# A change to a kernel

A Trainium2 kernel in raw Bass. Each change is traced through the code before it is run; then its result is given, and at the end why.

## The inputs

From the reference program:

~~~python
kernel_name = 'mk_macaron_d2_jaxref_r8_72b3ab'
~~~

The reference program's inputs, by name, type and shape:

~~~text
L0_attn_x: float32 [2, 1024, 256]
L0_attn_Wk: float32 [256, 256]
L0_attn_Wv: float32 [256, 256]
L0_attn_Wo: float32 [256, 256]
L0_attn_ln_gamma: float32 [256]
L0_attn_ln_beta: float32 [256]
L0_ffn_w_gate_router: float32 [8, 256]
L0_ffn_w_gate_proj: float32 [8, 96, 256]
L0_ffn_w_up_proj: float32 [8, 96, 256]
L0_ffn_w_down_proj: float32 [8, 256, 96]
L1_attn_wq_a: float32 [256, 64]
L1_attn_q_a_norm_w: float32 [64]
L1_attn_wq_b: float32 [64, 2048]
L1_attn_wkv_a: float32 [256, 128]
L1_attn_kv_a_norm_w: float32 [64]
L1_attn_wkv_b: float32 [64, 2048]
L1_attn_wo: float32 [1024, 256]
L1_ffn_gate_w: float32 [64, 256]
L1_ffn_w_gate: float32 [64, 176, 256]
L1_ffn_w_up: float32 [64, 176, 256]
L1_ffn_w_down: float32 [64, 256, 176]
L1_ffn_sh_gate: float32 [352, 256]
L1_ffn_sh_up: float32 [352, 256]
L1_ffn_sh_down: float32 [256, 352]
~~~

## The kernel

This version passes the check below. Parts that the changes do not touch are left out, as marked.

~~~python
from contextlib import ExitStack
import concourse.bass as bass
import numpy as np
from concourse import mybir
from concourse.alu_op_type import AluOpType as ALU
F32 = mybir.dt.float32
F32R = mybir.dt.float32r
BF16 = mybir.dt.bfloat16
U32 = mybir.dt.uint32
I32 = mybir.dt.int32
ACT = mybir.ActivationFunctionType
AX = mybir.AxisListType.X
P = 128
BATCH, SEQ, D = 2, 1024, 256
TOKENS = BATCH * SEQ
TILES = TOKENS // P
DK = D // P
GT = 4
GROUPS = TILES // GT
GW = GT * P
# ... lines 21 to 26 left out
HG = 8
NBG = BATCH * (H0 // HG)
STEP_SCALE = 2.0 / (MB * DH0)
E1, F1, K1, FS = 64, 176, 6, 352
# ... lines 31 to 36 left out
SHARED = [(0, 128), (128, 128), (256, 96)]
NH, NOPE, ROPE, RANK, VD = 16, 64, 64, 64, 64
SM_SCALE = (NOPE + ROPE) ** -0.5
KT_TILES = SEQ // P
class Steps:
    def __init__(self, eng, sem, base=0):
        self.eng, self.sem, self.base, self.n = eng, sem, base, 0
# ... lines 44 to 53 left out
def over_groups(eng, body):
    with eng.Fori(0, GROUPS - 1) as g:
        body(g, False)
    body(GROUPS - 1, True)
# ... lines 58 to 63 left out
def previous(par, nth):
    return nth if par else nth - 1
# ... lines 66 to 73 left out
class Core:
    def __init__(self, nc, ctx, io):
        self.nc, self.ctx, self.io = nc, ctx, io
        sb = lambda name, shape, dt=F32: ctx.enter_context(nc.sbuf_tensor(name, shape, dt))
        self.X = sb("X", [P, TILES, D])
# ... lines 79 to 84 left out
        self.cleared = ctx.enter_context(nc.semaphore("cleared"))
        self.scores = [ctx.enter_context(nc.psum_tensor(f"banks{i}", [P, 1024], F32)) for i in range(2)]
        self.bank = [self.scores[i // 2][:, (i % 2) * 512:(i % 2 + 1) * 512] for i in range(4)]
        self.bank += [ctx.enter_context(nc.psum_tensor(f"bank{i}", [P, 512], F32))[:, :] for i in range(4, 8)]
    def semaphores(self, ctx, prefix):
        own = []
        def over():
            self.nc.clear_and_free_semaphores(own)
            self.nc.all_engine_barrier()
        def sem(name):
            own.append(self.nc.alloc_semaphore(f"{prefix}_{name}"))
            return own[-1]
        ctx.callback(over)
# ... lines 98 to 104 stand in the diff
        self.stats = sb("ln_stats", [P, GT, 6])
        self.moments = sb("ln_moments", [P, GT, 2])
        self.std = sb("ln_std", [P, GT])
# ... lines 108 to 114 stand in the diff
        self.rstd_done = sem("ln_rstd_done")
        self.xn_done = sem("xn_done")
        self.turned = sem("xn_turned")
        self.xg_done = sem("xg_done")
        self.xt_done = sem("xt_done")
    def vector(self, dve, g, xn_free=None, par=0):
        for j in range(GT):
            dve.bn_stats(self.stats[:, j, :], self.src[:, GT * g + j, :]).then_inc(self.stats_done, 1)
# ... lines 123 to 134 left out
    def scalar_std(self, act, g):
        act.wait_ge(self.moments_done, GT * g + GT)
        act.activation(self.std[:, :], self.moments[:, :, 1], ACT.Sqrt,
                       bias=self.core.eps[:, 0:1]).then_inc(self.std_done, 1)
    def tensor(self, pe, g, banks_free=None, par=0):
        pe.wait_ge(self.xn_done, g + 1)
        for s, v in banks_free or []:
            pe.wait_ge(s, v)
        for k in range(DK):
            for j in range(GT):
                last = pe.transpose(self.core.bank[self.BANKS[k]][:, j * P:(j + 1) * P],
                                    self.xn[par][:, j, k * P:(k + 1) * P], self.core.ident[:, :])
        last.then_inc(self.turned, 1)
    def scalar_copies(self, act, g, xg_free=None):
        act.wait_ge(self.turned, g + 1)
# ... lines 150 to 165 left out
def load_stage(core):
    nc, io = core.nc, core.io
    with ExitStack() as ctx:
        loaded = core.semaphores(ctx, "load")("loaded")
        block = ctx.enter_context(nc.Block())
        @block.sync
        def _(sp):
            x = io["x"].rearrange("(t p) d -> p t d", p=P)
            for q in range(4):
                sp.dma_start(core.X[:, 4 * q:4 * q + 4, :], x[:, 4 * q:4 * q + 4, :]).then_inc(loaded, 16)
            sp.dma_start(core.ident[:, :], io["ident"]).then_inc(loaded, 16)
            sp.wait_ge(loaded, 80)
        @block.vector
        def _(dve):
            dve.memset(core.zero[:, :], 0.0)
            dve.memset(core.eps[:, 0:1], LN_EPS)
            dve.memset(core.eps[:, 1:2], RMS_EPS)
def clear_slots(core, sp):
    view = core.slots_x.rearrange("(e p j) d -> e p (j d)", p=P, j=CT)
    with sp.Fori(0, E1) as e:
        sp.dma_start(view[bass.ds(e, 1), :, :].rearrange("a p n -> (a p) n"), core.zero[:, :]).then_inc(core.cleared, 16)
def store_stage(core):
    nc = core.nc
    with ExitStack() as ctx:
        stored = core.semaphores(ctx, "store")("stored")
        block = ctx.enter_context(nc.Block())
        @block.sync
        def _(sp):
            out = core.io["out"].rearrange("(t p) d -> p t d", p=P)
            for q in range(4):
                sp.dma_start(out[:, 4 * q:4 * q + 4, :], core.X[:, 4 * q:4 * q + 4, :]).then_inc(stored, 16)
            sp.wait_ge(stored, 64)
def small_moe_stage(core, name, clear=False):
    nc, io, X, B = core.nc, core.io, core.X, core.bank
    FIRST, SECOND = 4, 8
    ROUTE = FIRST + SECOND
    with ExitStack() as ctx:
        sb = lambda n, shape, dt=F32: ctx.enter_context(nc.sbuf_tensor(f"{name}_{n}", shape, dt))
        two = lambda n, shape, dt=F32: [sb(f"{n}{i}", shape, dt) for i in range(2)]
        sem = core.semaphores(ctx, f"{name}")
        norm = Norm(core, ctx, name, sem, X, keep_xt=False)
        w_router = sb("w_router", [P, DK, E0])
# ... lines 208 to 212 left out
        iota = sb("iota", [P, E0])
# ... lines 214 to 224 left out
        weight = sb("weight", [P, GT, E0])
        halves = sb("halves", [P, GT, P])
        weight_t = sb("weight_t", [P, GW], F32R)
        silu = two("silu", [P, GW])
        hidden = two("hidden", [P, GW])
# ... lines 230 to 232 left out
        weights_in = sem("weights_in")
# ... lines 234 to 245 left out
        gate_up_mm = sem("gate_up_mm")
        spread_mm = sem("spread_mm")
        silu_done = sem("silu_done")
# ... lines 249 to 252 left out
        down_mm = sem("down_mm")
        added = sem("added")
        block = ctx.enter_context(nc.Block())
        @block.sync
        def _(sp):
            for dst, src in ((w_router, "l0_router"), (iota, "iota8"), (spread_f, "spread")):
                sp.dma_start(dst[:], io[src]).then_inc(small_in, 16)
            for i, src in enumerate(("l0_gate", "l0_up", "l0_down")):
                sp.dma_start(raw[i][:, :], io[src].rearrange("p k f -> p (k f)")).then_inc(weights_in, 16)
                sp.wait_ge(weights_in, 16 * i + 16)
            if clear:
                clear_slots(core, sp)
        @block.tensor
        def _(pe):
# ... lines 267 to 278 left out
            def gate_up(g, par, c):
# ... lines 280 to 282 left out
                for i in range(2):
                    bank = B[2 * (c % 2) + i][:, :]
                    for k in range(DK):
                        at = slice((k * C0 + c) * P, (k * C0 + c + 1) * P)
# ... lines 287 to 289 left out
                last.then_inc(gate_up_mm, 1)
# ... lines 291 to 296 left out
            def down(g, par, j):
                if j == 0:
                    pe.wait_ge(lo_done, C0 * g + C0)
                    pe.wait_ge(w_lo_done, 3)
                pe.wait_ge(added, GT * g + j + 1)
                for c in range(C0):
                    for n, (h, w) in enumerate(((hidden_hi, w_hi), (hidden_hi, w_lo), (hidden_lo, w_hi))):
                        last = pe.matmul(B[4][:, 0:D], h[par][:, c, j * P:(j + 1) * P], w[2][:, c * D:(c + 1) * D],
                                         start=(c == 0 and n == 0), stop=(c == C0 - 1 and n == 2))
                last.then_inc(down_mm, 1)
            def group(g, par, nth, last_group):
                first = isinstance(g, int) and g == 0
                for c in range(C0):
                    gate_up(g, par, c)
                    if c < GT and not first:
                        down(g - 1, 1 - par, c)
                    if c == 2 and not last_group:
                        norm.tensor(pe, g + 1, [(score_read, g + 1), (weight_done, g + 1)])
                    if c == 3 and not last_group:
                        scores(g + 1)
# ... lines 317 to 325 left out
        def _(act):
# ... lines 327 to 336 left out
            def group(g, par, nth, last_group):
                for c in range(C0):
# ... lines 339 to 343 left out
                    act.wait_ge(gate_up_mm, n + 1)
                    act.activation(silu[c % 2][:, :], B[2 * (c % 2)][:, :], ACT.Silu).then_inc(silu_done, 1)
                    act.wait_ge(weighted, n + 2)
                    act.copy(hidden_hi[par][:, c, :], hidden[c % 2][:, :]).then_inc(hi_done, 1)
# ... lines 348 to 361 left out
        def _(pool):
# ... lines 363 to 367 left out
            def group(g, par, nth, last_group):
                if not last_group:
                    split(g + 1, 1 - par)
# ... lines 371 to 377 left out
        def _(dve):
# ... lines 379 to 424 left out
            def add(g, j):
                t = GT * g + j
                dve.wait_ge(down_mm, t + 1)
                dve.tensor_tensor(X[:, t, :], B[4][:, 0:D], X[:, t, :], ALU.add).then_inc(added, 1)
            def group(g, par, nth, last_group):
                first = isinstance(g, int) and g == 0
# ... lines 431 to 461 left out
def ttt_project(core, keys, v_dram):
    nc, io, B = core.nc, core.io, core.bank
    with ExitStack() as ctx:
        sb = lambda n, shape, dt=F32: ctx.enter_context(nc.sbuf_tensor(f"ttt_{n}", shape, dt))
        sem = core.semaphores(ctx, "ttt")
        norm = Norm(core, ctx, "ttt", sem, core.X)
# ... lines 468 to 474 left out
        weights_in = sem("weights_in")
# ... lines 476 to 481 left out
        block = ctx.enter_context(nc.Block())
        @block.sync
        def _(sp):
            for dst, src in ((w_k, "ttt_k"), (w_k_rot, "ttt_k_rot"), (w_v, "ttt_v"), (cos, "cos_a"), (sin, "sin_a")):
                sp.dma_start(dst[:], io[src]).then_inc(weights_in, 16)
            sp.sem_inc(values_out, 16)
            out = v_dram.rearrange("(t p) d -> p t d", p=P)
            with sp.Fori(0, GROUPS) as g:
                sp.wait_ge(values_read, g + 2)
                sp.dma_start(out[:, bass.ds(GT * g, GT), :], values[:, :, :]).then_inc(values_out, 16)
            sp.wait_ge(values_out, 16 * GROUPS + 16)
        @block.tensor
        def _(pe):
            def group(g, last_group):
# ... lines 496 to 513 left out
            pe.wait_ge(weights_in, 80)
            over_groups(pe, group)
        @block.scalar
        def _(act):
            def group(g, last_group):
                if not last_group:
                    norm.scalar_std(act, g + 1)
                act.wait_ge(values_mm, g + 1)
                act.wait_ge(values_out, 16 * g + 16)
                for q in range(2):
                    last = act.copy(values[:, 2 * q:2 * q + 2, :],
                                    B[4 + q][:, :].rearrange("p (j d) -> p j d", d=D))
                last.then_inc(values_read, 1)
                if not last_group:
                    norm.scalar_copies(act, g + 1, [(values_mm, g + 1)])
# ... lines 529 to 533 left out
        def _(dve):
            def group(g, last_group):
                if not last_group:
                    norm.vector(dve, g + 1, [(norm.turned, g + 1)])
                at = bass.ds(GW * g, GW)
# ... lines 539 to 545 left out
                dve.tensor_tensor(keys[:, :, at], keys[:, :, at], turned_part[:, :, :], ALU.add).then_inc(keys_done, 1)
# ... lines 547 to 549 left out
            dve.wait_ge(weights_in, 80)
            over_groups(dve, group)
            dve.wait_ge(keys_done, GROUPS + 1)
def ttt_scan(core, keys, read, v_dram, z_dram):
    nc, io, B = core.nc, core.io, core.bank
# ... lines 555 to 557 left out
    with ExitStack() as ctx:
        sb = lambda n, shape, dt=F32: ctx.enter_context(nc.sbuf_tensor(f"scan_{n}", shape, dt))
        sem = core.semaphores(ctx, "scan")
# ... lines 561 to 568 left out
        turned = sem("turned")
# ... lines 570 to 575 left out
        block = ctx.enter_context(nc.Block())
# ... lines 577 to 580 left out
        def _(sp):
            sp.dma_start(mask[:, :], io["head_mask"]).then_inc(loaded, 16)
            sp.dma_start(start[:, :, :], io["w_start"].rearrange("p (b e) -> p b e", e=DH0)).then_inc(loaded, 16)
# ... lines 584 to 596 left out
        def _(dve):
            kv = keys[:, :, :].rearrange("p h (b s) -> p (h b) s", b=BATCH)
            def spread_keys(t, par):
                src = kv[:, :, bass.ds(MB * t, MB)].unsqueeze(2).to_broadcast([P, NBG, HG, MB])
                m = mask[:, :].unsqueeze(1).unsqueeze(3).to_broadcast([P, NBG, HG, MB])
                dve.tensor_tensor(k_fm[:, par, :, :].rearrange("p b (h s) -> p b h s", s=MB), src, m, ALU.mult).then_inc(spread, 1)
# ... lines 603 to 625 left out
        def _(pe):
            def turn(t, par):
# ... lines 628 to 631 left out
                last.then_inc(turned, 1)
# ... lines 633 to 651 left out
        def _(act):
            def step(t, par, final):
                act.wait_ge(turned, t + 1)
                act.activation(k_tm[:, par, :, :], B[2 + par][:, :].rearrange("p (b k) -> p b k", k=P),
                               ACT.Copy, scale=-STEP_SCALE).then_inc(k_tm_done, 1)
            over_pairs(act, STEPS0, step)
def ttt_output(core, z_dram):
    nc, io, X, B = core.nc, core.io, core.X, core.bank
    with ExitStack() as ctx:
        sb = lambda n, shape, dt=F32: ctx.enter_context(nc.sbuf_tensor(f"tout_{n}", shape, dt))
        sem = core.semaphores(ctx, "tout")
# ... lines 663 to 666 left out
        norm = Norm(core, ctx, "tout", sem, z, scale=gamma, shift=beta, keep_xt=False)
        loaded = sem("loaded")
        out_mm = sem("out_mm")
        added = sem("added")
        block = ctx.enter_context(nc.Block())
        @block.sync
        def _(sp):
            sp.dma_start(z[:, :, :], z_dram.rearrange("(t p) d -> p t d", p=P)).then_inc(loaded, 16)
            for dst, src in ((w_o, "ttt_o"), (gamma, "ttt_gamma"), (beta, "ttt_beta")):
                sp.dma_start(dst[:], io[src]).then_inc(loaded, 16)
        @block.tensor
        def _(pe):
            def group(g, last_group):
                pe.wait_ge(norm.xg_done, g + 1)
                pe.wait_ge(added, g + 1)
                for j in range(GT):
                    for k in range(DK):
                        last = pe.matmul(B[j // 2][:, (j % 2) * D:(j % 2 + 1) * D],
                                         norm.xg[:, k, j * P:(j + 1) * P], w_o[:, k, :],
                                         start=(k == 0), stop=(k == DK - 1))
                last.then_inc(out_mm, 1)
                if not last_group:
                    norm.tensor(pe, g + 1, norm.banks_read(g))
# ... lines 690 to 693 left out
        def _(act):
            def group(g, last_group):
                if not last_group:
                    norm.scalar_std(act, g + 1)
                    norm.scalar_copies(act, g + 1, [(out_mm, g + 1)])
            norm.scalar_std(act, 0)
            act.wait_ge(loaded, 64)
            norm.scalar_copies(act, 0)
            over_groups(act, group)
        @block.vector
        def _(dve):
            def group(g, last_group):
                if not last_group:
                    norm.vector(dve, g + 1, [(norm.turned, g + 1)])
                dve.wait_ge(out_mm, g + 1)
                for q in range(2):
                    rows = X[:, bass.ds(GT * g + 2 * q, 2), :]
                    last = dve.tensor_tensor(rows, rows, B[q][:, :].rearrange("p (j d) -> p j d", d=D), ALU.add)
                last.then_inc(added, 1)
            dve.sem_inc(added, 1)
            dve.wait_ge(loaded, 64)
            norm.vector(dve, 0)
            over_groups(dve, group)
def big_moe_stage(core, name, absorbed=None):
    nc = core.nc
# ... lines 719 to 741 stand in the diff
        ones = sb("ones", [P, P], BF16)
        score = sb("score", [P, GT, E1])
        top = sb("top", [P, GT, 1])
        total = sb("total", [P, GT, 1])
        inverse = sb("inverse", [P, GT, 1])
        best = sb("best", [P, GT, 8])
        best_at = sb("best_at", [P, GT, 8], U32)
        expert = sb("expert", [P, GT, K1])
        share = sb("share", [P, GT, K1])
        hot = sb("hot", [P, GT, K1, E1])
        taken = sb("taken", [P, GT, E1], BF16)
        before = sb("before", [P, E1])
        before_b = sb("before_b", [P, E1], BF16)
        group_sum = sb("group_sum", [P, E1])
        place = sb("place", [P, GT, K1])
# ... lines 757 to 764 stand in the diff
        routing = sem("routing")
        exp_done = sem("exp_done")
        place_mm = sem("place_mm")
        slots_done = sem("slots_done")
# ... lines 769 to 787 stand in the diff
                pe.wait_ge(norm.xt_done, g + 1)
                for j in range(GT):
                    for k in range(DK):
                        last = pe.matmul(B[6][:, j * E1:(j + 1) * E1], norm.xg[:, k, j * P:(j + 1) * P],
                                         w_router[:, k, :], start=(k == 0), stop=(k == DK - 1))
                last.then_inc(score_mm, 1)
            def places(g):
                pe.wait_ge(routing, ROUTE * g + FIRST)
                pe.wait_ge(carried, 2 * g + 1)
                for j in range(GT):
                    out = B[7][:, j * E1:(j + 1) * E1]
                    pe.matmul(out, earlier[:, :], taken[:, j, :], start=True, stop=False)
                    for i in range(j):
# ... lines 801 to 834 stand in the diff
        def _(act):
# ... lines 836 to 848 stand in the diff
            over_buffered_groups(act, group)
        @block.vector
        def _(dve):
            def route(g, par):
                s = Steps(dve, routing, ROUTE * g)
                dve.wait_ge(score_mm, g + 1)
# ... lines 855 to 869 left out
                s.then(dve.tensor_copy(expert[:, :, :], best_at[:, :, 0:K1]))
                s.then(dve.tensor_reduce(total[:, :, :], best[:, :, 0:K1], AX, ALU.add))
                s.then(dve.tensor_scalar(total[:, :, :], total[:, :, :], 1e-20, 2.0, ALU.add, ALU.mult))
                s.then(dve.reciprocal(inverse[:, :, :], total[:, :, :]))
                dve.tensor_tensor(share[:, :, :], best[:, :, 0:K1], inverse[:, :, :].to_broadcast([P, GT, K1]),
                                  ALU.mult)
                for j in range(GT):
                    last = dve.tensor_tensor(hot[:, j, :, :], iota[:, :].unsqueeze(1).to_broadcast([P, K1, E1]),
                                             expert[:, j, :].unsqueeze(2).to_broadcast([P, K1, E1]), ALU.is_equal)
                s.then(last)
                with nc.allow_low_precision("sums of ones"):
# ... lines 881 to 888 stand in the diff
                    last = dve.tensor_tensor(hot[:, j, :, :], hot[:, j, :, :], at, ALU.mult)
                s.then(last)
                s.then(dve.tensor_reduce(place[:, :, :], hot[:, :, :, :], AX, ALU.add))
                dve.scalar_tensor_tensor(slot_f[:, :, :], expert[:, :, :], float(CAP), place[:, :, :],
                                         ALU.mult, ALU.add)
                s.then(dve.tensor_scalar(late[:, :, :], place[:, :, :], float(CAP), None, ALU.is_ge))
                s.then(dve.scalar_tensor_tensor(slot_f[:, :, :], late[:, :, :], NOWHERE, slot_f[:, :, :],
                                                ALU.mult, ALU.add))
                s.then(dve.tensor_scalar(late[:, :, :], late[:, :, :], -1.0, 1.0, ALU.mult, ALU.add))
                s.then(dve.tensor_tensor(weight[:, bass.ds(GT * g, GT), :], share[:, :, :], late[:, :, :], ALU.mult))
                s.then(dve.tensor_copy(slot[:, bass.ds(GT * g, GT), :], slot_f[:, :, :]))
                s.then(dve.tensor_reduce(group_sum[:, :], taken[:, :, :].rearrange("p j e -> p e j"), AX, ALU.add))
                assert s.n == ROUTE
                dve.tensor_copy(slot_now[par][:, :].rearrange("p (j k) -> p j k", k=K1), slot_f[:, :, :]
                                ).then_inc(slots_done, 1)
# ... lines 904 to 940 stand in the diff
            pool.wait_ge(core.cleared, 16 * E1)
            def group(g, par, nth, last_group):
                pool.wait_ge(slots_done, g + 1)
                pool.sem_inc(begun, 1)
                for j in range(GT):
                    for k in range(K1):
                        at = slot_now[par][:, j * K1 + k:j * K1 + k + 1]
                        pool.indirect_dma_start(out=core.slots_x, out_offset=bass.IndirectOffsetOnAxis(ap=at, axis=0),
                                                in_=norm.xn[par][:, j, :], in_offset=None, bounds_check=SLOTS - 1,
                                                oob_is_err=False).then_inc(scattered[par], 16)
            over_buffered_groups(pool, group)
            for par in range(2):
                pool.wait_ge(scattered[par], 16 * GT * K1 * GROUPS // 2)
def big_moe_experts(core, name):
    nc, io, B = core.nc, core.io, core.bank
    W = 2 * FA + FBM
    with ExitStack() as ctx:
        sb = lambda n, shape, dt=F32: ctx.enter_context(nc.sbuf_tensor(f"{name}_e_{n}", shape, dt))
        two = lambda n, shape, dt=F32: [sb(f"{n}{i}", shape, dt) for i in range(2)]
        sem = core.semaphores(ctx, f"{name}_e")
# ... lines 961 to 986 left out
        turned = sem("turned")
# ... lines 988 to 991 left out
        silu_done = sem("silu_done")
        hidden_done = sem("hidden_done")
        hidden_hi_done = sem("hidden_hi_done")
        hidden_lo_done = sem("hidden_lo_done")
        down_mm = sem("down_mm")
# ... lines 997 to 999 left out
        block = ctx.enter_context(nc.Block())
# ... lines 1001 to 1012 left out
        first = lambda e: isinstance(e, int) and e == 0
        @block.sync
        def _(sp):
# ... lines 1016 to 1020 left out
            def load_rows(e, par):
                sp.dma_start(rows[par][:, 0, :], down_view[0:FA, e, :]).then_inc(rows_in[par], 16)
                for at in (0, UB):
                    sp.dma_start(rows[par][at:at + FB, 1, :], down_view[FA:F1, e, :]).then_inc(rows_in[par], 16)
# ... lines 1025 to 1028 left out
            def step(e, par, nth, last):
                if last is None:
                    sp.wait_ge(turned, e + 2)
# ... lines 1032 to 1046 left out
            sp.wait_ge(turned, 1)
# ... lines 1048 to 1055 left out
        def _(pe):
            def turn(e, par, nth):
                pe.wait_ge(x_in[par], 16 * nth)
# ... lines 1059 to 1064 left out
                last.then_inc(turned, 1)
            def gate_up(e, par, nth):
# ... lines 1067 to 1069 left out
                for at, m, b, done in ((0, FA, 0, None), (FA, FA, 1, a_mm), (2 * FA, FBM, 2, b_mm)):
                    if b != 1:
                        pe.wait_ge(hidden_done, 2 * e + (2 if b else 1))
# ... lines 1073 to 1078 left out
            def down(e, par, nth):
# ... lines 1080 to 1083 left out
                for j in range(CT):
                    out = B[3 + j // 2][:, (j % 2) * D:(j % 2 + 1) * D]
                    at = slice(j * P, (j + 1) * P)
# ... lines 1087 to 1093 left out
                last.then_inc(down_mm, 1)
# ... lines 1095 to 1104 left out
        def _(act):
            def split(e, par, nth):
                act.wait_ge(turned, e + 1)
                for k in range(DK):
                    act.copy(xt_hi[par][:, k, :], B[6 + k][:, 0:CAP]).then_inc(xt_hi_done, 1)
                act.wait_ge(w_in[par], 16 * nth)
                act.copy(w_hi[par][:, :, :], w[par][:, :, :]).then_inc(w_hi_done, 1)
            def silu(e, par):
                act.wait_ge(a_mm, e + 1)
                act.activation(silu_a[:, :], B[0][:, 0:CAP], ACT.Silu).then_inc(silu_done, 1)
                act.wait_ge(b_mm, e + 1)
                act.activation(silu_b[:, :], B[2][0:FB, 0:CAP], ACT.Silu).then_inc(silu_done, 1)
                act.wait_ge(hidden_done, 2 * e + 3)
                act.copy(hidden_a_hi[par][:, :], hidden_a[par][:, :]).then_inc(hidden_hi_done, 1)
                act.wait_ge(hidden_done, 2 * e + 4)
                act.copy(hidden_b_halves[par][0:FB, :], hidden_b[par][:, :]).then_inc(hidden_hi_done, 1)
            def output(e, par, nth):
                act.wait_ge(stored[par], 16 * nth)
                act.wait_ge(down_mm, e + 1)
# ... lines 1124 to 1164 left out
        def _(dve):
# ... lines 1166 to 1171 left out
            def hidden(e, par):
                dve.wait_ge(silu_done, 2 * e + 1)
                dve.tensor_tensor(hidden_a[par][:, :], silu_a[:, :], B[1][:, 0:CAP], ALU.mult).then_inc(hidden_done, 1)
                dve.wait_ge(silu_done, 2 * e + 2)
                dve.tensor_tensor(hidden_b[par][:, :], silu_b[:, :], B[2][UB:UB + FB, 0:CAP], ALU.mult
                                  ).then_inc(hidden_done, 1)
# ... lines 1178 to 1183 left out
            def output(e, par, nth):
                dve.wait_ge(stored[par], 16 * nth)
                dve.wait_ge(down_mm, e + 1)
                dve.tensor_copy(y[par][:, 2, :], B[4][:, 0:D]).then_inc(y_dve, 1)
            def step(e, par, nth, last):
                if last != 0:
                    split(e + 1, 1 - par)
                hidden(e, par)
                if not first(e):
                    output(e - 1, 1 - par, previous(par, nth))
            dve.sem_inc(y_dve, 1)
            dve.sem_inc(hidden_done, 2)
# ... lines 1196 to 1202 stand in the diff
        sem = core.semaphores(ctx, f"{name}_c")
        at = [sb(f"at{i}", [P, K1], U32) for i in range(2)]
        rows = [sb(f"rows{i}", [P, K1, D]) for i in range(2)]
        begun = sem("begun")
# ... lines 1207 to 1228 stand in the diff
                    pool.indirect_dma_start(out=rows[par][:, k, :], out_offset=None, in_=core.slots_y,
# ... lines 1230 to 1260 stand in the diff
    with ExitStack() as ctx:
        sb = lambda n, shape, dt=F32R: ctx.enter_context(core.nc.sbuf_tensor(f"mla_{n}", shape, dt))
        latent = sb("latent", [P, TILES, 2 * RANK])
        keys_hi = sb("keys_hi", [P, TOKENS])
        keys_lo = sb("keys_lo", [P, TOKENS])
        q_latent = sb("q_latent", [P, TOKENS])
        mla_project(core, latent, keys_hi, keys_lo, q_latent)
        mla_attend(core, latent, keys_hi, keys_lo, q_latent, absorbed.q_weight, absorbed.q_swapped, absorbed.o_weight)
def mla_project(core, latent, keys_hi, keys_lo, q_latent):
    nc, io, X, B = core.nc, core.io, core.X, core.bank
    W = 2 * RANK + ROPE
    CHAIN = 9
    with ExitStack() as ctx:
        sb = lambda n, shape, dt=F32: ctx.enter_context(nc.sbuf_tensor(f"mlap_{n}", shape, dt))
        sem = core.semaphores(ctx, "mlap")
        norm = Norm(core, ctx, "mlap", sem, X, keep_xt=False)
# ... lines 1277 to 1290 left out
        weights_in = sem("weights_in")
# ... lines 1292 to 1294 left out
        turned = sem("turned")
# ... lines 1296 to 1300 left out
        block = ctx.enter_context(nc.Block())
        @block.sync
        def _(sp):
            for dst, src in ((w_a, "mla_a"), (norm_w, "mla_norms"), (cos, "cos_k"), (sin, "sin_k")):
                sp.dma_start(dst[:], io[src]).then_inc(weights_in, 16)
        @block.tensor
        def _(pe):
            def group(g, last_group):
# ... lines 1309 to 1324 left out
                last.then_inc(turned, 1)
            pe.sem_inc(turned, 1)
            norm.tensor(pe, 0)
            pe.wait_ge(weights_in, 64)
            over_groups(pe, group)
        @block.scalar
        def _(act):
            def group(g, last_group):
                if not last_group:
                    norm.scalar_std(act, g + 1)
                    norm.scalar_copies(act, g + 1, [(proj_mm, g + 1)])
                act.wait_ge(chain, CHAIN * g + 4)
                act.activation(rms[:, :, :], mean_sq[:, :, :], ACT.Sqrt, bias=core.eps[:, 1:2],
                               scale=1.0 / RANK).then_inc(rms_done, 1)
                act.wait_ge(turned, g + 2)
                act.copy(q_latent[:, bass.ds(GW * g, GW)], B[2][:, :])
                act.copy(keys_hi[:, bass.ds(GW * g, GW)], B[3][:, :]).then_inc(keys_copied, 1)
# ... lines 1342 to 1345 left out
        def _(pool):
# ... lines 1347 to 1356 left out
            pool.wait_ge(kept, GROUPS + 1)
        @block.vector
        def _(dve):
            def group(g, last_group):
# ... lines 1361 to 1372 left out
                dve.wait_ge(turned, g + 1)
# ... lines 1374 to 1394 left out
                at = bass.ds(GW * g, GW)
# ... lines 1396 to 1400 left out
            dve.wait_ge(weights_in, 64)
            over_groups(dve, group)
class Absorbed:
    def __init__(self, core, ctx):
        self.core = core
        sb = lambda n, shape, dt=F32R: ctx.enter_context(core.nc.sbuf_tensor(f"mla_{n}", shape, dt))
        self.q_weight = [sb(f"q_weight{i}", [P, NH, RANK + ROPE]) for i in range(2)]
        self.q_swapped = [sb(f"q_swapped{i}", [P, NH, ROPE]) for i in range(2)]
        self.o_weight = sb("o_weight", [P, NH // 2, D], F32)
    def inputs(self, ctx, sem):
        sb = lambda n, shape, dt=F32: ctx.enter_context(self.core.nc.sbuf_tensor(f"mlab_{n}", shape, dt))
# ... lines 1412 to 1415 left out
        self.weight = sb("weight", [P, NH, RANK + ROPE])
# ... lines 1417 to 1422 left out
    def sync(self, sp):
        io = self.core.io
        for dst, src in ((self.w_q[:], "mla_q_nope"), (self.w_k[:], "mla_k"), (self.w_v[:], "mla_v"),
                         (self.w_o[:], "mla_o"), (self.weight[0:RANK, :, RANK:], "mla_q_pe"),
                         (self.weight[RANK:, :, RANK:], "mla_q_pe"), (self.swapped[0:RANK], "mla_q_pe_swapped"),
                         (self.swapped[RANK:], "mla_q_pe_swapped")):
            sp.dma_start(dst, io[src]).then_inc(self.loaded, 16)
    def tensor(self, pe):
        B = self.core.bank
        pe.wait_ge(self.loaded, 128)
        for h in range(NH):
            last = pe.matmul(B[h // 8][:, (h % 8) * RANK:(h % 8 + 1) * RANK], self.w_q[:, h, :], self.w_k[:, h, :],
                             start=True, stop=True)
        last.then_inc(self.q_mm, 1)
        for h in range(NH):
            rows = slice(0, RANK) if h % 2 == 0 else slice(RANK, 2 * RANK)
            last = pe.matmul(B[2 + h // 4][rows, (h // 2 % 2) * D:(h // 2 % 2 + 1) * D], self.w_v[:, h, :],
                             self.w_o[:, h, :], start=True, stop=True)
        last.then_inc(self.o_mm, 1)
    def scalar(self, act):
        B = self.core.bank
# ... lines 1444 to 1450 left out
        act.copy(self.q_weight[0][:], self.weight[:]).then_inc(self.hi_done, 1)
# ... lines 1452 to 1454 left out
    def vector(self, dve):
        dve.wait_ge(self.hi_done, 1)
        dve.tensor_tensor(self.q_weight[1][:], self.weight[:], self.q_weight[0][:].bitcast(F32), ALU.subtract)
        dve.tensor_tensor(self.q_swapped[1][:], self.swapped[:], self.q_swapped[0][:].bitcast(F32), ALU.subtract)
def mla_attend(core, latent, keys_hi, keys_lo, q_latent, q_weight, q_swapped, o_weight):
    nc, io, X, B = core.nc, core.io, core.X, core.bank
# ... lines 1461 to 1464 left out
    with ExitStack() as ctx:
        sb = lambda n, shape, dt=F32: ctx.enter_context(nc.sbuf_tensor(f"att_{n}", shape, dt))
        sem = core.semaphores(ctx, "att")
# ... lines 1468 to 1484 left out
        summed = sb("summed", [P, GT, RANK])
# ... lines 1486 to 1502 left out
        turned = [sem(f"turned{q}") for q in range(2)]
# ... lines 1504 to 1515 left out
        added = sem("added")
        block = ctx.enter_context(nc.Block())
# ... lines 1518 to 1530 left out
        def _(sp):
            sp.dma_start(cos[:, :], io["cos_q"]).then_inc(loaded, 16)
            sp.dma_start(sin[:, :], io["sin_q"]).then_inc(loaded, 16)
        @block.tensor
        def _(pe):
# ... lines 1536 to 1547 left out
            def scores(b, hh, par, j):
# ... lines 1549 to 1551 left out
                at = slice(j * P, (j + 1) * P)
# ... lines 1553 to 1644 left out
        def _(act):
# ... lines 1646 to 1652 left out
            def exps(h, hh, j):
                act.wait_ge(bias_done, GT * hh + j + 1)
                act.activation(probs[j % 2][:, :], core.scores[j % 2][:, :], ACT.Exp, bias=bias[:, j % 2:j % 2 + 1],
                               scale=SM_SCALE, accum_out=total[:, h, j:j + 1]).then_inc(exp_done, 1)
# ... lines 1657 to 1694 left out
        def _(pool):
# ... lines 1696 to 1704 left out
            def rotate(hh, par, half):
                at = bass.ds(GW * half, GW)
# ... lines 1707 to 1793 left out
def moe_mla_stage(core):
    with ExitStack() as ctx:
        absorbed = Absorbed(core, ctx)
# ... lines 1797 to 1802 left out
        core = Core(nc, ctx, io)
# ... lines 1804 to 1832 left out
def laid_out(i):
# ... lines 1834 to 1874 left out
    a["iota64"] = np.tile(np.arange(E1, dtype=np.float32), (P, 1))
# ... lines 1876 to 1879 left out
def kernel(**inputs):
# ... lines 1881 to 1884 left out
    io = {n.removeprefix("in_"): nc.dram_tensor(n, a.shape, mybir.dt.from_np(a.dtype), kind="ExternalInput").ap()
          for n, a in arrays.items()}
    io["out"] = nc.dram_tensor("out", (TOKENS, D), F32, kind="ExternalOutput").ap()
# ... lines 1888 to 1890 left out
~~~

## The check

Each version is built for the chip and then run in the instruction-level simulator with its race detector on. The run must end, and the outputs must be finite and agree with the reference within bounds. A version can fail by a data race, a semaphore race, a deadlock, NaN or inf, wrong values, a read of memory that it has not written, or a refusal by the build. The simulator fills memory that was never written with NaN and refuses most reads of bytes that still belong to an earlier tile.

## Change 1, to the kernel above

~~~diff
--- before.py
+++ after.py
@@ -98,7 +98,7 @@
         return sem
 class Norm:
     BANKS = (6, 7)
-    def __init__(self, core, ctx, name, sem, src, scale=None, shift=None, keep_xt=True, buffers=1):
+    def __init__(self, core, ctx, name, sem, src, scale=None, shift=None, keep_xt=True, buffers=1, xt=None):
         nc = core.nc
         self.core, self.src, self.scale, self.shift, self.keep_xt = core, src, scale, shift, keep_xt
         sb = lambda n, shape, dt=F32: ctx.enter_context(nc.sbuf_tensor(f"{name}_{n}", shape, dt))
@@ -108,7 +108,7 @@
         self.rstd = sb("ln_rstd", [P, GT])
         self.xn = [sb(f"xn{i}", [P, GT, D]) for i in range(buffers)]
         self.xg = sb("xg", [P, DK, GW])
-        self.xt = sb("xt", [P, DK, TOKENS]) if keep_xt else None
+        self.xt = (xt or sb("xt", [P, DK, TOKENS])) if keep_xt else None
         self.stats_done = sem("ln_stats_done")
         self.moments_done = sem("ln_moments_done")
         self.std_done = sem("ln_std_done")
@@ -719,23 +719,20 @@
     with ExitStack() as ctx:
         weight = ctx.enter_context(nc.sbuf_tensor(f"{name}_weight", [P, TILES, K1], F32))
         slot = ctx.enter_context(nc.sbuf_tensor(f"{name}_slot", [P, TILES, K1], U32))
-        big_moe_route(core, name, weight, slot)
+        xt = ctx.enter_context(nc.sbuf_tensor(f"{name}_xt", [P, DK, TOKENS], F32))
+        big_moe_route(core, name, weight, slot, xt)
         big_moe_experts(core, name)
-        big_moe_combine(core, name, weight, slot, absorbed)
-def big_moe_route(core, name, weight, slot):
+        big_moe_combine(core, name, weight, slot, xt, absorbed)
+def big_moe_route(core, name, weight, slot, xt):
     nc, io, X, B = core.nc, core.io, core.X, core.bank
     FIRST, SECOND = 14, 8
     ROUTE = FIRST + SECOND
     NOWHERE = 1.0e6
-    NC = len(SHARED)
     with ExitStack() as ctx:
         sb = lambda n, shape, dt=F32: ctx.enter_context(nc.sbuf_tensor(f"{name}_r_{n}", shape, dt))
         sem = core.semaphores(ctx, f"{name}_r")
-        norm = Norm(core, ctx, f"{name}_r", sem, X, buffers=2)
+        norm = Norm(core, ctx, f"{name}_r", sem, X, buffers=2, xt=xt)
         w_router = sb("w_router", [P, DK, E1])
-        w_gate = sb("w_gate", [P, DK, FS])
-        w_up = sb("w_up", [P, DK, FS])
-        w_down = sb("w_down", [P, NC, D])
         iota = sb("iota", [P, E1])
         earlier_f = sb("earlier_f", [P, P])
         earlier = sb("earlier", [P, P], BF16)
@@ -757,8 +754,6 @@
         late = sb("late", [P, GT, K1])
         slot_f = sb("slot_f", [P, GT, K1])
         slot_now = [sb(f"slot_now{i}", [P, GT * K1], U32) for i in range(2)]
-        silu = sb("silu", [P, 2, GW])
-        hidden = sb("hidden", [P, NC, GW])
         weights_in = sem("weights_in")
         consts = sem("consts")
         score_mm = sem("score_mm")
@@ -769,19 +764,11 @@
         begun = sem("begun")
         scattered = [sem(f"scattered{i}") for i in range(2)]
         carried = sem("carried")
-        gate_up_mm = sem("gate_up_mm")
-        silu_done = sem("silu_done")
-        hidden_done = sem("hidden_done")
-        down_mm = sem("down_mm")
-        added = sem("added")
         block = ctx.enter_context(nc.Block())
         @block.sync
         def _(sp):
-            for dst, src in ((w_router, "l1_router"), (w_gate, "sh_gate"), (w_up, "sh_up"), (iota, "iota64"),
-                             (earlier_f, "earlier")):
+            for dst, src in ((w_router, "l1_router"), (iota, "iota64"), (earlier_f, "earlier")):
                 sp.dma_start(dst[:], io[src]).then_inc(weights_in, 16)
-            for c, (at, n) in enumerate(SHARED):
-                sp.dma_start(w_down[0:n, c, :], io["sh_down"][at:at + n, :]).then_inc(weights_in, 16)
         @block.tensor
         def _(pe):
             def scores(g):
@@ -801,34 +788,13 @@
                         pe.matmul(out, ones[:, :], taken[:, i, :], start=False, stop=False)
                     last = pe.matmul(out, ones[:, :], before_b[:, :], start=False, stop=True)
                 last.then_inc(place_mm, 1)
-            def gate_up(g, c):
-                at, n = SHARED[c]
-                pe.wait_ge(hidden_done, NC * g + (2 if c == 2 else 1))
-                for w, b in ((w_gate, B[2 * (c % 2)]), (w_up, B[2 * (c % 2) + 1])):
-                    for k in range(DK):
-                        last = pe.matmul(b[0:n, :], w[:, k, at:at + n], norm.xt[:, k, bass.ds(GW * g, GW)],
-                                         start=(k == 0), stop=(k == DK - 1))
-                last.then_inc(gate_up_mm, 1)
-            def down(g):
-                pe.wait_ge(hidden_done, NC * g + NC + 1)
-                pe.wait_ge(added, g + 1)
-                for j in range(GT):
-                    for c, (_, n) in enumerate(SHARED):
-                        last = pe.matmul(B[4 + j // 2][:, (j % 2) * D:(j % 2 + 1) * D],
-                                         hidden[0:n, c, j * P:(j + 1) * P], w_down[0:n, c, :],
-                                         start=(c == 0), stop=(c == NC - 1))
-                last.then_inc(down_mm, 1)
             def group(g, par, nth, last_group):
                 scores(g)
-                gate_up(g, 0)
-                gate_up(g, 1)
                 places(g)
-                gate_up(g, 2)
                 if not last_group:
                     norm.tensor(pe, g + 1, [(slots_done, g + 1)], 1 - par)
-                down(g)
             norm.tensor(pe, 0)
-            pe.wait_ge(weights_in, 128)
+            pe.wait_ge(weights_in, 48)
             pe.wait_ge(consts, 2)
             over_buffered_groups(pe, group)
         @block.scalar
@@ -836,13 +802,8 @@
             def group(g, par, nth, last_group):
                 act.wait_ge(routing, ROUTE * g + 3)
                 act.activation(score[:, :, :], score[:, :, :], ACT.Exp).then_inc(exp_done, 1)
-                for c, (_, n) in enumerate(SHARED):
-                    if c == 2 and not last_group:
-                        norm.scalar_std(act, g + 1)
-                    act.wait_ge(gate_up_mm, NC * g + c + 1)
-                    act.wait_ge(hidden_done, NC * g + (2 if c == 2 else 1))
-                    act.activation(silu[0:n, c % 2, :], B[2 * (c % 2)][0:n, :], ACT.Silu).then_inc(silu_done, 1)
                 if not last_group:
+                    norm.scalar_std(act, g + 1)
                     norm.scalar_copies(act, g + 1, [(score_mm, g + 1)])
             norm.scalar_std(act, 0)
             norm.scalar_copies(act, 0)
@@ -881,8 +842,6 @@
                     s.then(dve.tensor_reduce(taken[:, :, :], hot[:, :, :, :].rearrange("p j k e -> p j e k"),
                                              AX, ALU.add))
                 assert s.n == FIRST
-                if not isinstance(g, int) or g > 0:
-                    add(g - 1)
                 dve.wait_ge(place_mm, g + 1)
                 for j in range(GT):
                     at = B[7][:, j * E1:(j + 1) * E1].unsqueeze(1).to_broadcast([P, K1, E1])
@@ -904,37 +863,22 @@
                 dve.tensor_tensor(before[:, :], before[:, :], group_sum[:, :], ALU.add).then_inc(carried, 1)
                 dve.wait_ge(carried, 2 * g + 2)
                 dve.tensor_copy(before_b[:, :], before[:, :]).then_inc(carried, 1)
-            def add(g):
-                dve.wait_ge(down_mm, g + 2)
-                for j in range(GT):
-                    last = dve.scalar_tensor_tensor(X[:, GT * g + j, :], B[4 + j // 2][:, (j % 2) * D:(j % 2 + 1) * D],
-                                                    0.5, X[:, GT * g + j, :], ALU.mult, ALU.add)
-                last.then_inc(added, 1)
             def group(g, par, nth, last_group):
                 route(g, par)
-                dve.wait_ge(down_mm, g + 1)
-                for c, (_, n) in enumerate(SHARED):
-                    dve.wait_ge(silu_done, NC * g + c + 1)
-                    dve.tensor_tensor(hidden[0:n, c, :], silu[0:n, c % 2, :], B[2 * (c % 2) + 1][0:n, :],
-                                      ALU.mult).then_inc(hidden_done, 1)
-                    if c == 0 and not last_group:
-                        first = isinstance(g, int) and g == 0
-                        norm.vector(dve, g + 1, [] if first else
-                                    [(norm.turned, g), (scattered[1 - par], 16 * GT * K1 * previous(par, nth))],
-                                    1 - par)
-            dve.sem_inc(hidden_done, 1)
-            dve.sem_inc(added, 1)
-            dve.sem_inc(down_mm, 1)
+                if not last_group:
+                    first = isinstance(g, int) and g == 0
+                    norm.vector(dve, g + 1, [] if first else
+                                [(norm.turned, g), (scattered[1 - par], 16 * GT * K1 * previous(par, nth))],
+                                1 - par)
             norm.vector(dve, 0)
             dve.memset(ones[:, :], 1.0)
             dve.memset(before[:, :], 0.0)
             dve.memset(before_b[:, :], 0.0).then_inc(carried, 1)
-            dve.wait_ge(weights_in, 128)
+            dve.wait_ge(weights_in, 48)
             dve.tensor_copy(earlier[:, :], earlier_f[:, :]).then_inc(consts, 1)
             dve.wait_ge(carried, 1)
             dve.sem_inc(consts, 1)
             over_buffered_groups(dve, group)
-            add(GROUPS - 1)
             dve.wait_ge(carried, 2 * GROUPS + 1)
         @block.gpsimd
         def _(pool):
@@ -1196,7 +1140,75 @@
             split(0, 0)
             over_steps(dve, step)
             output(E1 - 1, 1, E1 // 2)
-def big_moe_combine(core, name, weight, slot, absorbed):
+class SharedExpert:
+    NC = len(SHARED)
+    def __init__(self, core, ctx, name, sem, xt):
+        self.core, self.xt = core, xt
+        sb = lambda n, shape, dt=F32: ctx.enter_context(core.nc.sbuf_tensor(f"{name}_sh_{n}", shape, dt))
+        self.w_gate = sb("w_gate", [P, DK, FS])
+        self.w_up = sb("w_up", [P, DK, FS])
+        self.w_down = sb("w_down", [P, self.NC, D])
+        self.silu = sb("silu", [P, 2, GW])
+        self.hidden = sb("hidden", [P, self.NC, GW])
+        self.weights_in = sem("weights_in")
+        self.gate_up_mm = sem("gate_up_mm")
+        self.silu_done = sem("silu_done")
+        self.hidden_done = sem("hidden_done")
+        self.down_mm = sem("down_mm")
+        self.added = sem("added")
+    def sync(self, sp):
+        io = self.core.io
+        sp.dma_start(self.w_gate[:], io["sh_gate"]).then_inc(self.weights_in, 16)
+        sp.dma_start(self.w_up[:], io["sh_up"]).then_inc(self.weights_in, 16)
+        for c, (at, n) in enumerate(SHARED):
+            sp.dma_start(self.w_down[0:n, c, :], io["sh_down"][at:at + n, :]).then_inc(self.weights_in, 16)
+    def tensor(self, pe):
+        B, NC = self.core.bank, self.NC
+        def gate_up(g, c):
+            at, n = SHARED[c]
+            pe.wait_ge(self.hidden_done, NC * g + (2 if c == 2 else 1))
+            for w, b in ((self.w_gate, B[2 * (c % 2)]), (self.w_up, B[2 * (c % 2) + 1])):
+                for k in range(DK):
+                    last = pe.matmul(b[0:n, :], w[:, k, at:at + n], self.xt[:, k, bass.ds(GW * g, GW)],
+                                     start=(k == 0), stop=(k == DK - 1))
+            last.then_inc(self.gate_up_mm, 1)
+        pe.wait_ge(self.weights_in, 16 * (2 + NC))
+        with pe.Fori(0, GROUPS) as g:
+            for c in range(NC):
+                gate_up(g, c)
+            pe.wait_ge(self.hidden_done, NC * g + NC + 1)
+            pe.wait_ge(self.added, g + 1)
+            for j in range(GT):
+                for c, (_, n) in enumerate(SHARED):
+                    last = pe.matmul(B[4 + j // 2][:, (j % 2) * D:(j % 2 + 1) * D],
+                                     self.hidden[0:n, c, j * P:(j + 1) * P], self.w_down[0:n, c, :],
+                                     start=(c == 0), stop=(c == NC - 1))
+            last.then_inc(self.down_mm, 1)
+        pe.wait_ge(self.hidden_done, NC * GROUPS + 1)
+        pe.wait_ge(self.added, GROUPS + 1)
+    def scalar(self, act):
+        B, NC = self.core.bank, self.NC
+        with act.Fori(0, GROUPS) as g:
+            for c, (_, n) in enumerate(SHARED):
+                act.wait_ge(self.gate_up_mm, NC * g + c + 1)
+                act.wait_ge(self.hidden_done, NC * g + (2 if c == 2 else 1))
+                act.activation(self.silu[0:n, c % 2, :], B[2 * (c % 2)][0:n, :], ACT.Silu).then_inc(self.silu_done, 1)
+    def vector_start(self, dve):
+        dve.sem_inc(self.hidden_done, 1)
+        dve.sem_inc(self.added, 1)
+    def vector_hidden(self, dve, g, c):
+        _, n = SHARED[c]
+        dve.wait_ge(self.silu_done, self.NC * g + c + 1)
+        dve.tensor_tensor(self.hidden[0:n, c, :], self.silu[0:n, c % 2, :], self.core.bank[2 * (c % 2) + 1][0:n, :],
+                          ALU.mult).then_inc(self.hidden_done, 1)
+    def vector_add(self, dve, g):
+        B, X = self.core.bank, self.core.X
+        dve.wait_ge(self.down_mm, g + 1)
+        for j in range(GT):
+            last = dve.scalar_tensor_tensor(X[:, GT * g + j, :], B[4 + j // 2][:, (j % 2) * D:(j % 2 + 1) * D],
+                                            0.5, X[:, GT * g + j, :], ALU.mult, ALU.add)
+        last.then_inc(self.added, 1)
+def big_moe_combine(core, name, weight, slot, xt, absorbed):
     nc, X = core.nc, core.X
     with ExitStack() as ctx:
         sb = lambda n, shape, dt=F32: ctx.enter_context(nc.sbuf_tensor(f"{name}_c_{n}", shape, dt))
@@ -1207,22 +1219,28 @@
         picked = sem("picked")
         gathered = [sem(f"gathered{i}") for i in range(2)]
         summed = sem("summed")
+        shared = SharedExpert(core, ctx, name, sem, xt)
         if absorbed:
             absorbed.inputs(ctx, sem)
         block = ctx.enter_context(nc.Block())
-        if absorbed:
-            @block.sync
-            def _(sp):
+        @block.sync
+        def _(sp):
+            shared.sync(sp)
+            if absorbed:
                 absorbed.sync(sp)
-            @block.tensor
-            def _(pe):
+        @block.tensor
+        def _(pe):
+            shared.tensor(pe)
+            if absorbed:
                 absorbed.tensor(pe)
-            @block.scalar
-            def _(act):
+        @block.scalar
+        def _(act):
+            shared.scalar(act)
+            if absorbed:
                 absorbed.scalar(act)
         @block.gpsimd
         def _(pool):
-            def tile(t, par, left, nth):
+            def tile(t, par, nth):
                 pool.wait_ge(picked, t + 1)
                 pool.sem_inc(begun, 1)
                 for k in range(K1):
@@ -1230,31 +1248,35 @@
                                             in_offset=bass.IndirectOffsetOnAxis(ap=at[par][:, k:k + 1], axis=0),
                                             bounds_check=SLOTS - 1, oob_is_err=False).then_inc(gathered[par], 16)
             with pool.Fori(0, TILES // 2) as i:
-                tile(2 * i, 0, 0, i + 1)
-                tile(2 * i + 1, 1, 0, i + 1)
+                tile(2 * i, 0, i + 1)
+                tile(2 * i + 1, 1, i + 1)
         @block.vector
         def _(dve):
             def pick(t, par):
                 dve.tensor_copy(at[par][:, :], slot[:, t, :]).then_inc(picked, 1)
-            def tile(t, par, left, nth):
+            def tile(t, par, nth, again):
                 dve.wait_ge(gathered[par], 16 * K1 * nth)
                 for k in range(K1):
                     dve.wait_ge(summed, K1 * t + k + 1)
                     dve.scalar_tensor_tensor(X[:, t, :], rows[par][:, k, :], weight[:, t, k:k + 1], X[:, t, :],
                                              ALU.mult, ALU.add).then_inc(summed, 1)
-                if not left:
+                if again:
                     dve.wait_ge(summed, K1 * t + K1 + 1)
                     pick(t + 2, par)
+            def group(g, last_group):
+                for j in range(GT):
+                    tile(GT * g + j, j % 2, GT // 2 * g + j // 2 + 1, not last_group or j < 2)
+                    if j < SharedExpert.NC:
+                        shared.vector_hidden(dve, g, j)
+                dve.wait_ge(summed, K1 * GT * (g + 1) + 1)
+                shared.vector_add(dve, g)
             dve.memset(rows[0][:, :, :], 0.0)
             dve.memset(rows[1][:, :, :], 0.0).then_inc(summed, 1)
             dve.wait_ge(summed, 1)
             pick(0, 0)
             pick(1, 1)
-            with dve.Fori(0, TILES // 2 - 1) as i:
-                tile(2 * i, 0, 0, i + 1)
-                tile(2 * i + 1, 1, 0, i + 1)
-            tile(TILES - 2, 0, 2, TILES // 2)
-            tile(TILES - 1, 1, 1, TILES // 2)
+            shared.vector_start(dve)
+            over_groups(dve, group)
             if absorbed:
                 absorbed.vector(dve)
 def mla_stage(core, absorbed):
~~~

### Trace

1. Hunks in order.
 - `Norm.__init__` gains `xt=None`; `self.xt` is the passed tensor or a new one.
 - `big_moe_stage` allocates `{name}_xt` `[P, DK, TOKENS]` F32 and passes it to route and combine.
 - Route loses `w_gate`, `w_up`, `w_down`, `silu`, `hidden` and five semaphores. Its loads fall from 8 to 3.
 - Route PE loses `gate_up` and `down`; its wait goes from 128 to 48.
 - Route ACT loses Silu, and `scalar_std` follows Exp directly.
 - Route DVE loses `add`, the hidden loop and three `sem_inc` lines.
 - `SharedExpert` is new: banks 0-5, six semaphores, weights, `silu`, `hidden`.
 - Combine runs it on SP, PE, ACT and DVE ahead of `absorbed`, and DVE's tile loop now goes by groups of four.

2. Space. `xt` is 2·2048·4 = 16384 bytes per partition, and it now also lives through experts and combine. In route it replaces the same allocation while 5.6 + 3 + 4 + 6 KiB leave.
 In combine, `SharedExpert` adds 2816 + 2816 + 3072 + 4096 + 6144 = 18944 bytes. The known residents include `X` 16 KiB, `xt` 16 KiB, `rows` 12 KiB and `Absorbed` 32 KiB. The expert buffers and part of `absorbed.inputs` are left out, so no exact total can be formed. What is visible is far from the roughly 208 KiB usable.

3. Route load count. Three DMAs give 48, and PE and DVE both wait for 48. `w_router`, `iota` and `earlier_f` are all covered by the full sum.

4. Could route deadlock without the shared work?
 - Group 0: PE `scores(0)` waits `xt_done` 1, which comes from the ACT preamble. DVE `route(0)` takes `score_mm` 1; ACT Exp follows `routing` 3.
 - PE `places(0)` needs `routing` 14 and `carried` 1, the latter from the memset. DVE takes `place_mm` 1 and finishes with `slots_done` 1, then runs `norm.vector(1)` with an empty wait list.
 - ACT `scalar_std(1)` waits for those moments; PE `norm.tensor(1)` needs `xn_done` 2 and `slots_done` 1. ACT copies after `turned` 2, and `scores(1)` proceeds at `xt_done` 2.
 - Middle, g=2: `norm.vector(3)` waits `turned` 2 and the scatter count of group 1. Both belong to earlier work.
 - Last group: no next norm is asked for by any of the three engines. No cycle.

5. The removed waits in route: `hidden_done`, `added`, `down_mm`, `silu_done`, `gate_up_mm`. Did any also protect something that stays?
 - `xn[1-par]` is held by `(norm.turned, g)` and `scattered[1 - par]`, both kept. That scatter wait also precedes the next write of `slot_now[1-par]`.
 - `xg` is held by `[(score_mm, g + 1)]`, since `scores` is its reader.
 - Banks 6 and 7 before the transposes: DVE reads them before `slots_done`, and PE waits `(slots_done, g + 1)`.
 - Banks 6 and 7 before the next `scores` and `places`: PE first waits `xt_done`. The lines inside `scalar_copies` that order its two copies are left out and are not changed.
 - `taken` and `before_b` are rewritten after `place_mm`.
 - `X` is now only read in route, so the removed `add` leaves no hazard.

6. Does `xt` hold all its data when combine reads it? Each group writes its own `GW` columns, and PE's `scores(g)` waits `xt_done` g+1, up to 4 at the last group. The block and `self.nc.all_engine_barrier()` in `over` follow. Experts gets no handle to it, and its allocation spans all three calls. The content is the same normalised input that the shared expert used before.

7. `hidden_done` arithmetic, NC=3, start value 1.
 - g=0: `gate_up` c=0 and c=1 pass at 1, using banks 0,1 and 2,3. c=2 waits 2, meaning hidden c=0 has read bank 1; that hidden itself waited `silu_done` 1, so Silu has left bank 0.
 - ACT c=2 rewrites `silu[0]` also at 2, after its reader.
 - `down` waits 4: all three hidden slices.
 - g=1: c=0 waits 4, so group 0's c=2 has left banks 0,1 and `silu[0]`.
 - g=3: `down` waits 13, and the final PE wait is 3·4+1 = 13.

8. `hidden` lost its explicit `dve.wait_ge(down_mm, g + 1)` ahead of the writes. Can DVE overwrite `hidden[c]` while `down(g-1)` reads it? `vector_add(dve, g)` ends every group with `dve.wait_ge(self.down_mm, g + 1)`, and `down_mm` now starts at 0. Group 1's first hidden write follows a wait for `down_mm` 1, so it cannot.

9. `added` starts at 1. `down(0)` passes at 1 and `down(3)` needs 4, after adds 0 to 2. The last add makes 5, and PE waits `GROUPS + 1` = 5. Banks 4 and 5 are therefore read before reuse. Within one bank the j and j+1 products use different column halves one after another, each complete before the next `start`. The Trainium skill says the bits, not the data, are cleared, so the first half survives.

10. Combine's tile counts. t = 4g+j, parity j%2, nth = 2g + j//2 + 1.
 - g=0: nth 1,1,2,2. g=3: 7,7,8,8. This equals t//2+1.
 - `again` is true for t up to 13, giving picks 2 to 15; with `pick(0, 0)` and `pick(1, 1)` that is 16, matching pool's 16 trips.
 - `summed` starts at 1 and gains 6 per tile. After group 0 it is 25, and the wait is 6·4·1+1 = 25. After group 3: 97, wait 97.
 `pick` still follows the tile's `summed` wait, so pool cannot refill rows being read.

11. `X` read after write on DVE: the skill warns that same-engine order alone can give stale reads. `vector_add` comes after `dve.wait_ge(summed, K1 * GT * (g + 1) + 1)`, covering all four tiles. The next group's tiles are other rows. The last add is covered by PE's `added` wait before the block ends.

12. Deadlock in combine: DVE in group g waits for gathers, which depend only on earlier picks. It then waits for `silu_done` 3g+1..3, which need `gate_up` and the earlier hidden values in the same order. `vector_add` needs `down`, whose three slices DVE has already produced. Pool depends on DVE alone. No circular wait arises.

13. `absorbed` on the same banks: its matmuls write banks 0-5 after `shared.tensor` ends with `hidden_done` 13 and `added` 5, so every Silu, hidden and add read is finished. Its loads use `self.loaded`, separate from `weights_in`. The latter's five DMAs sum to 80 = 16·(2+3), the PE wait.

14. Operands: `w_down` and `hidden` for c=2 are read only on partitions 0:96, which are loaded or written. Each DVE operation has one PSUM input. New semaphore names under `{name}_c` do not repeat the printed ones. In `xt or sb(...)` the passed tensor must be truthy; the printed lines do not show otherwise.

15. Weighing: no certain fault is found. Unseen are the exact space total and the truth value of the handle. The riskiest new access is the write of `hidden` without its own wait, closed by `dve.wait_ge(self.down_mm, g + 1)` in `vector_add`. Next is the reuse of banks 0-5 by `absorbed`, closed by the two final PE waits. The forecast is that the version passes, with only a rounding change from the later shared add.

Verdict before the run: it passes the check (chance of passing: 87 in 100).

### Result

The version passed the check.

## Why change 1 passed

A near version failed with a data race:

~~~text
RaceCondition: Single-core race (core 0)
READ(X) without proper synchronization with prior op WRITE(X) which is DVE instruction #1877, but this READ is only synchronized with DVE instructions through #1876.
[cut]
~~~

From that version to this one:

~~~diff
--- before.py
+++ after.py
@@ -1269,4 +1269,5 @@
                     if j < SharedExpert.NC:
                         shared.vector_hidden(dve, g, j)
+                dve.wait_ge(summed, K1 * GT * (g + 1) + 1)
                 shared.vector_add(dve, g)
             dve.memset(rows[0][:, :, :], 0.0)
~~~

`vector_add` reads and rewrites the same rows of `X` that the tile loop has just summed into, so the tightest spot is the end of the last group. Every `summed` step waits for the one before it: tile 15's sixth step waits for 6·15+5+1 = 96, which leaves only its own write uncovered.

In groups 0 to 2, `if again:` supplies the missing wait before `pick` (25, 49, 73 at j=3). In the last group `not last_group or j < 2` is false for j=2 and j=3, so nothing there waits for 97. `dve.wait_ge(self.down_mm, g + 1)` does not help: PE's `down` depends on the hidden slices, the last of which DVE issues after tile 14.

The near version lacks `dve.wait_ge(summed, K1 * GT * (g + 1) + 1)`. Its message says a READ of `X` is synchronized "only" through DVE #1876, not the WRITE #1877. The pair is likely tile 15's last accumulate and `vector_add` at j=3. The added line asks for 97 there; in the earlier groups it repeats a wait already made.

The rule comes from the skill page on VectorE and the message: same-engine order does not make a read after write safe. Whether the near version would give stale data on a chip is not run.

The trace in hindsight. The forecast was right. Step 11 decided it: it quotes the `summed` wait and applies the same-engine rule, though it does not see that only the last group depends on that line. Step 15 ranks the `hidden` write riskiest; the near version broke at `X`.

Step 2, "5.6 + 3 + 4 + 6 KiB": the two weights are 5632 bytes, 5.5 KiB. Step 10, "pool's 16 trips": `pool.Fori(0, TILES // 2)` makes 8 trips of two `tile` calls, 16 calls.

Step 5 rests partly on left-out lines for the reads of bank 6, step 6 for the copy into `xt`, and step 14 for the remaining semaphore names. The pass settles the doubts about total space and the truth value of `xt`.

To carry over. When a vector update is moved behind an accumulation loop on the same tensor, check the loop's last trip: a wait that sits inside a conditional refill may be missing exactly there, and VectorE program order does not replace it.
